# A change to a kernel

A Trainium2 kernel in raw Bass for eight cores. Each change is traced through the code before it is run; then its result is given, and at the end why.

## The inputs

From the reference program:

~~~python
kernel_name = 'mk_prb_d1_jaxref_1024_d9d627'
~~~

The reference program's inputs, by name, type and shape, before any split over the cores:

~~~text
L0_attn_x: float32 [16, 2048, 1024]
L0_attn_Wqkv: float32 [1024, 3072]
L0_attn_bqkv: float32 [3072]
L0_attn_Wproj: float32 [1024, 1024]
L0_attn_bproj: float32 [1024]
L0_attn_mapping: int32 [4096]
L0_ffn_w_gate: float32 [2816, 1024]
L0_ffn_w_up: float32 [2816, 1024]
L0_ffn_w_down: float32 [1024, 2816]
~~~

## The kernel

This version passes the check below. Parts that the changes do not touch are left out, as marked.

~~~python
import numpy as np
import ml_dtypes
import concourse.bass as bass
import concourse.mybir as mybir
from concourse.bass_utils import run_bass_kernel_spmd
from concourse.bass_core_rust import IndirectOffsetOnAxis
from contextlib import ExitStack
F32 = mybir.dt.float32
BF16 = mybir.dt.bfloat16
F16 = mybir.dt.float16
I32 = mybir.dt.int32
U16 = mybir.dt.uint16
U32 = mybir.dt.uint32
I16 = mybir.dt.int16
AF = mybir.ActivationFunctionType
ALU = mybir.AluOpType
AX = mybir.AxisListType
SEQ = 2048
D = 1024
NT = SEQ // 128
NSEQ = 2
H = 16
I3 = 3072
FI = 2816
NKC = D // 128
NIC = FI // 128
SCALE = 0.125
VW = 16 * 65
HU = FI // 2
HB = HU // 128
NB = HU // 16
ROUND1 = 1.5 * 2.0 ** 23
SMALL = 2.0 ** 14
QSCALE = 4.0 * (1.0 - 2.0 ** -22) * SMALL
BITS = 1.5 * 2.0 ** 32
RSQRT_SEED = float(0x5F375A86)
class Sem:
    def __init__(self, handle):
        self.h = handle
        self.v = 0
    def inc(self, inst, n=1):
        inst.then_inc(self.h, n)
        self.v += n
        return self.v
def build_nc():
    nc = bass.Bass("TRN2", target_bir_lowering=False)
    xin = nc.dram_tensor("xin", [NSEQ * SEQ, D], F32, kind="ExternalInput").ap()
    Wqkv = nc.dram_tensor("Wqkv", [D, I3], F32, kind="ExternalInput").ap()
    bqkv = nc.dram_tensor("bqkv", [1, I3], F32, kind="ExternalInput").ap()
    Wproj = nc.dram_tensor("Wproj", [D, D], F32, kind="ExternalInput").ap()
    bproj = nc.dram_tensor("bproj", [1, D], F32, kind="ExternalInput").ap()
    map_cols = nc.dram_tensor("map_cols", [128, 68], I32, kind="ExternalInput").ap()
    row_no = nc.dram_tensor("row_no", [128, 2], F32, kind="ExternalInput").ap()
    wg = nc.dram_tensor("wg", [FI, D], F32, kind="ExternalInput").ap()
    wu = nc.dram_tensor("wu", [FI, D], F32, kind="ExternalInput").ap()
    wd = nc.dram_tensor("wd", [D, FI], F32, kind="ExternalInput").ap()
    ones_in = nc.dram_tensor("ones_in", [1, 128], BF16, kind="ExternalInput").ap()
    ident_in = nc.dram_tensor("ident_in", [128, 128], BF16, kind="ExternalInput").ap()
    bqk_cols = nc.dram_tensor("bqk_cols", [128, 16], F32, kind="ExternalInput").ap()
    out = nc.dram_tensor("out", [NSEQ * SEQ, D], F32, kind="ExternalOutput").ap()
    k_dram = [nc.dram_tensor(f"k_dram{q}", [8 * 128, 512], BF16, kind="Internal").ap() for q in range(NSEQ)]
    v_dram = [nc.dram_tensor(f"v_dram{q}", [9 * 64, VW], BF16, kind="Internal").ap() for q in range(NSEQ)]
    partial_dram = nc.dram_tensor("partial_dram", [NSEQ * SEQ, D], F32, kind="Internal").ap()
    wd_dram = nc.dram_tensor("wd_dram", [D, FI], BF16, kind="Internal").ap()
    with ExitStack() as st:
        sb = lambda n, s, d: st.enter_context(nc.sbuf_tensor(n, s, d))
        mksem = lambda n: Sem(st.enter_context(nc.semaphore(n)))
        NJ = NSEQ * NT
        LNX = 3
# ... lines 70 to 75 left out
        wgqT = sb("wgqT", [128, NKC, FI], BF16)
        wuqT = sb("wuqT", [128, NKC, FI], BF16)
        early = wuqT[:].rearrange("p k n -> p (k n)")
        Wkv = early[:, 0:NKC * 2 * D].rearrange("p (k n) -> p k n", n=2 * D)
        kxT = early[:, 16384:20480].rearrange("p (k t) -> p k t", t=512)
        kst1 = early[:, 20480:22528].rearrange("p (s a k) -> p s a k", a=4, k=64)
        normed = wgqT[:].rearrange("p k n -> p (k n)")
        kst0 = normed[:, 8192:12288].rearrange("p (s a k) -> p s a k", a=8, k=64)
        vst0 = normed[:, 12288:12288 + 4 * VW].rearrange("p (g h c) -> p g h c", g=4, c=65)
        lnk = [normed[:, 2048 * i:2048 * (i + 1)].bitcast(F32) for i in range(4)]
        wdqT = sb("wdqT", [128, NIC, D], BF16)
        KEARLY = 14
        xq01 = sb("xq01", [128, 2 * D], BF16)
        xqT = [xq01[:, D * i:D * (i + 1)].rearrange("p (k t) -> p k t", t=128) for i in range(2)]
        row_r = sb("row_r", [128, 8], F32)
        row_n = sb("row_n", [128, 8], F32)
        blocks = lambda ap: ap.rearrange("p (g s) -> p g s", s=16)
        spread = lambda ap, nb: ap.rearrange("p g -> p g ()").broadcast_to((128, nb, 16))
        col = lambda ap: ap.rearrange("p t -> p t ()")
        st_op = mksem("st_op")
# ... lines 96 to 122 left out
        with ExitStack() as g1:
            g1sb = lambda n, s, d: g1.enter_context(nc.sbuf_tensor(n, s, d))
            g1ps = lambda n, s, d: g1.enter_context(nc.psum_tensor(n, s, d))
# ... lines 126 to 146 left out
            QT = [g1sb(f"QT{i}", [128, 8, 256], BF16) for i in range(2)]
# ... lines 148 to 150 left out
            E = [g1sb(f"E{i}", [128, 1024], BF16) for i in range(2)]
# ... lines 152 to 159 left out
            qidx = g1sb("qidx", [128, 32], I32)
# ... lines 161 to 173 left out
            for r in range(NIC):
                chunks.append((wu, wuqT[:, :, 128 * r:128 * (r + 1)], r, 0, D))
            FIRST_GATE, FIRST_UP = 3 * NKC, 3 * NKC + NIC
            FIRST_X = FIRST_UP + NIC - 5
            chunks[FIRST_X:FIRST_X] = [(xin, xqT[r][:, :, :], r, 0, D) for r in range(2)]
            NCH = len(chunks)
            PRO = 15
            TAIL = 3
            quota = [1 if J in (1, 2, 3, 4, 6, 8, 10, 12, 14, 16, 18) else 2 for J in range(NJ)]
            assert PRO + sum(quota) + TAIL == NCH + 1
            slots_of = lambda J: list(range(PRO + sum(quota[:J]), PRO + sum(quota[:J + 1]))) if J < NJ else []
            tail_slots = list(range(NCH + 1 - TAIL, NCH + 1))
            q_step = lambda J: ((J + 2 + J % 2) // 2, (J + 1) % 2)
            HCH = [(0, 6), (6, 6), (12, 4)]
            PRO_TURNS = [("t", "k", 0, j) for j in range(4)], [("t", "q", 0, j) for j in (0, 1)], [("t", "q", 0, j) for j in (2, 3)]
            turned_at = lambda J: ([("t", "q", (J + 5) // NT, (J + 5) % NT)] if 0 <= J and J + 5 < NJ else []) + \
                                  ([("t", "k", 1, J - 1)] if 1 <= J <= 4 else [])
            kv_at = lambda J: [("k", 1, J - 5)] if 5 <= J <= 8 else [("v", 1, J - 9)] if 9 <= J <= 12 else []
            order = PRO_TURNS[0] + [("k", 0, b) for b in range(4)] + PRO_TURNS[1] + [("v", 0, g) for g in range(4)] + \
                PRO_TURNS[2] + [("q", 0, 0), ("q", 0, 1), ("q", 1, 0), ("t", "q", 0, 4)]
            for J in range(NJ + 2):
                order += turned_at(J)
                if J >= 2:
                    order.append(("p", J - 2))
                if q_step(J)[0] < NJ // 2:
                    order.append(("q",) + q_step(J))
                order += kv_at(J)
                if 1 <= J <= NJ:
                    order.append(("a", J - 1))
            ring = {}
            taken = 0
            for key in order:
                ring[key] = taken
                taken += {"t": 1, "k": 2, "v": 2, "q": 2, "p": 2, "a": 1}[key[0]]
            pieces = [key for key in order if key[0] == "t"]
            kpiece = lambda q, g: pieces.index(("t", "k", q, g))
            qpiece = lambda J: pieces.index(("t", "q", J // NT, J % NT))
            NP = len(pieces)
            assert NP == 2 * 4 + NJ
            rows_of = lambda m: lnk[pieces[m][3]] if pieces[m][1] == "k" else lnx[(NT * pieces[m][2] + pieces[m][3]) % LNX]
            POSH = lambda h: 8 * (h % 2) + h // 2
            cld = mksem("cld")
            wqld, wkvld, wpld = mksem("wqld"), mksem("wkvld"), mksem("wpld")
            idx_a, idx_b, idx_c, idx_d, idx_ready = [mksem("idx_" + n) for n in ("a", "b", "c", "d", "ready")]
            zeroed, zst, ones_done = mksem("zeroed"), mksem("zst"), mksem("ones_done")
            ln_nm, ln_xn, xs_nm = mksem("ln_nm"), mksem("ln_xn"), mksem("xs_nm")
            wl = [mksem(f"wl{i}") for i in range(2)]
            wt = [mksem(f"wt{i}") for i in range(2)]
            w_am, w_sc, w_rc, w_v, w_k, w_vh, w_q, w_out = [
                mksem("w_" + n) for n in ("am", "sc", "rc", "v", "k", "vh", "q", "out")]
            gathk = [mksem(f"gathk{i}") for i in range(4)]
            gathq = [mksem(f"gathq{i}") for i in range(LNX)]
            r_full, r_free = mksem("r_full"), mksem("r_free")
            kvst = mksem("kvst")
            kvg = [mksem(f"kvg{i}") for i in range(3)]
            sc_half, pv_half = mksem("sc_half"), mksem("pv_half")
            sc_done, mx_done, nb_done, e_done, pv_done = [mksem(n) for n in
                                                         ("sc_done", "mx_done", "nb_done", "e_done", "pv_done")]
            ls_done, lr_done, at_done = mksem("ls_done"), mksem("lr_done"), mksem("at_done")
# ... lines 233 to 235 left out
            with nc.Block() as blk:
                @blk.sync
                def _(sync):
                    def w_store(c):
# ... lines 240 to 245 left out
                        if c == FIRST_GATE:
                            sync.wait_ge(ln_xn.h, kpiece(1, 3) + 1)
                            sync.wait_ge(kvst.h, 16 * 5)
                        if c == FIRST_UP:
                            sync.wait_ge(r_full.h, ring[("v", 1, 3)] + 2)
                            sync.wait_ge(kvst.h, 16 * (5 + 6))
                        if c == FIRST_X:
                            sync.wait_ge(ln_xn.h, NP)
                        sync.dma_start_transpose(out=wdst, in_=wcl[c % 2][:, 0:cw]).then_inc(wt[c % 2].h, 16)
                    def wd_early(r):
                        if r == 0:
                            sync.wait_ge(r_full.h, ring[("q", NJ // 2 - 1, 1)] + 2)
                            sync.wait_ge(wt[0].h, 16 * FIRST_GATE // 2)
                            sync.wait_ge(wt[1].h, 16 * FIRST_GATE // 2)
                        sync.dma_start_transpose(out=wdqT[:, 0:KEARLY, 128 * r:128 * (r + 1)],
                                                 in_=wd_dram[128 * r:128 * (r + 1), 0:128 * KEARLY]
                                                 ).then_inc(wdl_early.h, 16)
# ... lines 263 to 275 left out
                    for i, c in enumerate(tail_slots):
                        w_store(c - 1)
                        if i < 2:
                            wd_early(6 + i)
                    sync.wait_ge(wdl_early.h, 16 * NKC)
                    sync.wait_ge(wt[0].h, 16 * ((NCH + 1) // 2))
                    sync.wait_ge(wt[1].h, 16 * (NCH // 2))
                @blk.gpsimd
                def _(gpsimd):
                    def wkv_load(k):
                        gpsimd.dma_start(out=Wkv[:, k, :], in_=Wqkv[128 * k:128 * (k + 1), D:3 * D]).then_inc(wkvld.h, 16)
                    def gather_k(q, j):
                        if q == 1:
                            gpsimd.wait_ge(ln_xn.h, kpiece(0, j) + 1)
                        gpsimd.indirect_dma_start(lnk[j], None, xin[:, :],
                                                  IndirectOffsetOnAxis(kidx[:, 4 * q + j:4 * q + j + 1], 0)).then_inc(gathk[j].h, 16)
                    def gather_q(n):
                        if n >= LNX:
                            gpsimd.wait_ge(ln_xn.h, qpiece(n - LNX) + 1)
                        gpsimd.indirect_dma_start(lnx[n % LNX], None, xin[:, :],
                                                  IndirectOffsetOnAxis(qidx[:, n:n + 1], 0)).then_inc(gathq[n % LNX].h, 16)
                    def gather_kv(J):
                        q, j = J // NT, J % NT
                        if j == 0:
                            gpsimd.wait_ge(kvst.h, 16 * (5 + 6 * q))
                        if J >= 3:
                            gpsimd.wait_ge(pv_done.h, J - 2)
                        for b in range(2):
                            gpsimd.indirect_dma_start(Ks[J % 3][:, b, :], None, k_dram[q][:, :],
                                                      IndirectOffsetOnAxis(kblk[:, 2 * j + b:2 * j + b + 1], 0)
                                                      ).then_inc(kvg[J % 3].h, 16)
                        gpsimd.indirect_dma_start(Vs[J % 3][:, :], None, v_dram[q][:, :],
                                                  IndirectOffsetOnAxis(vblk[:, j:j + 1], 0)).then_inc(kvg[J % 3].h, 16)
                    for k in range(2):
                        wkv_load(k)
                    gpsimd.wait_ge(idx_ready.h, 6)
                    for j in range(4):
                        gather_k(0, j)
                    for k in range(2, NKC):
                        wkv_load(k)
                    gpsimd.dma_start(out=bv_bf[:], in_=bqkv[:, 2 * D:3 * D]).then_inc(wkvld.h, 16)
                    for n in range(3):
                        gather_q(n)
                    gpsimd.memset(vst[:], 0.0).then_inc(zeroed.h, 1)
                    gpsimd.wait_ge(zeroed.h, 1)
                    for q in range(NSEQ):
                        gpsimd.dma_start(out=v_dram[q][512:576, :],
                                         in_=vst[0:64].rearrange("p h c -> p (h c)")).then_inc(zst.h, 16)
                    for k in range(NKC):
                        gpsimd.dma_start(out=Wq[:, k, :], in_=Wqkv[128 * k:128 * (k + 1), 0:D]).then_inc(wqld.h, 16)
                    gpsimd.wait_ge(zst.h, 16 * NSEQ)
                    gpsimd.memset(vst[:, :, 64:65], 1.0).then_inc(ones_done.h, 1)
                    gpsimd.memset(vst0[:, :, :, 64:65], 1.0).then_inc(ones_done.h, 1)
                    for n in range(3, 5):
                        gather_q(n)
                    for k in range(NKC):
                        gpsimd.dma_start(out=Wproj_sb[:, k, :], in_=Wproj[128 * k:128 * (k + 1), :]).then_inc(wpld.h, 16)
                    gpsimd.dma_start(out=bproj_bf[:], in_=bproj[:, :]).then_inc(wpld.h, 16)
                    for j in range(4):
                        gather_k(1, j)
                    for n in range(5, 8):
                        gather_q(n)
                    gather_kv(0)
                    gather_kv(1)
                    for J in range(NJ):
                        if J + 8 < NJ:
                            gather_q(J + 8)
                        if J + 2 < NJ:
                            gather_kv(J + 2)
                @blk.tensor
                def _(tensor):
                    use = [0]
                    def bank():
                        n = use[0]
                        if n >= 3:
                            tensor.wait_ge(r_free.h, n - 2)
                        use[0] = n + 1
                        return psR[n % 3]
                    def turn(key, src):
                        assert use[0] == ring[key]
                        ps = bank()[:].bitcast(BF16)
                        mm = None
                        for k in range(NKC):
                            mm = tensor.transpose(ps[:, 128 * k:128 * (k + 1)], src[:, 128 * k:128 * (k + 1)], ident[:])
                        mm.then_inc(r_full.h, 1)
                    def turn_piece(m):
                        tensor.wait_ge(ln_xn.h, m + 1)
                        turn(pieces[m], xg[m % 2])
                    def turn_at(J):
                        tensor.wait_ge(at_done.h, J + 1)
                        turn(("a", J), at[:])
                    def k_blocks(q, b):
                        if b == 0:
                            tensor.wait_ge(r_free.h, ring[("t", "k", q, 3)] + 1)
                        assert use[0] == ring[("k", q, b)]
                        for a in (2 * b, 2 * b + 1):
                            ps = bank()
                            mm = None
                            for k in range(NKC):
                                mm = tensor.matmul(ps[:], Wkv[:, k, 128 * a:128 * (a + 1)], kxT[:, k, :],
                                                   start=(k == 0), stop=(k == NKC - 1))
                            mm.then_inc(r_full.h, 1)
                    def v_rows(q, g):
                        assert use[0] == ring[("v", q, g)]
                        for oc in range(2):
                            ps = bank()
                            for k in range(NKC):
                                tensor.matmul(ps[:], kxT[:, k, 128 * g:128 * (g + 1)],
                                              Wkv[:, k, D + 512 * oc:D + 512 * (oc + 1)], start=(k == 0), stop=False)
                            tensor.matmul(ps[:], ones_bf[0:1, :], bv_bf[0:1, 512 * oc:512 * (oc + 1)],
                                          start=False, stop=True).then_inc(r_full.h, 1)
                    def q_half(g, half):
                        src = xgT[g % 2]
                        if half == 0:
                            for j in (2 * g, 2 * g + 1):
                                tensor.wait_ge(r_free.h, ring[pieces[qpiece(j)]] + 1)
                        assert use[0] == ring[("q", g, half)]
                        for b in range(2 * half, 2 * half + 2):
                            ps = bank()
                            mm = None
                            for a in range(2):
                                for k in range(NKC):
                                    mm = tensor.matmul(ps[:, 256 * a:256 * (a + 1)],
                                                       Wq[:, k, 128 * (2 * b + a):128 * (2 * b + a + 1)],
                                                       src[:, k, :], start=(k == 0), stop=(k == NKC - 1))
                            mm.then_inc(r_full.h, 1)
                    def scores(J, par):
                        g = J // 2
                        if par == 0:
                            tensor.wait_ge(r_free.h, ring[("q", g, 1)] + 2)
                            tensor.wait_ge(kvg[J % 3].h, 48 * (J // 3 + 1))
                            if J >= 1:
                                tensor.wait_ge(e_half.h, J)
                        else:
                            tensor.wait_ge(sc_half.h, J + 1)
                            if J >= 1:
                                tensor.wait_ge(e_done.h, J)
                        p0 = 64 * par
                        mm = None
                        for a in range(8):
                            for b in range(2):
                                c0 = 128 * (J % 2) + 64 * b
                                mm = tensor.matmul(psS[64 * b:64 * b + 64, 64 * (8 * par + a):64 * (8 * par + a + 1)],
                                                   Ks[J % 3][p0:p0 + 64, b, 64 * a:64 * (a + 1)],
                                                   QT[g % 2][p0:p0 + 64, a, c0:c0 + 64], start=True, stop=True)
                        mm.then_inc((sc_half if par == 0 else sc_done).h, 1)
                    def pv(J, b):
                        if b == 0:
# ... lines 424 to 428 left out
                        p0 = 64 * b
                        mm = None
                        for h in range(H):
                            c0 = 512 * (h // 6) + 65 * (h % 6)
                            mm = tensor.matmul(psP[p0:p0 + 64, c0:c0 + 65], E[J % 2][p0:p0 + 64, 64 * POSH(h):64 * (POSH(h) + 1)],
                                               Vs[J % 3][p0:p0 + 64, 65 * h:65 * (h + 1)], start=True, stop=True)
                        mm.then_inc((pv_half if b == 0 else pv_done).h, 1)
                    def proj(J, oc):
                        if oc == 0:
                            tensor.wait_ge(r_free.h, ring[("a", J)] + 1)
                            assert use[0] == ring[("p", J)]
                        ps = bank()
                        for k in range(NKC):
                            tensor.matmul(ps[:], atT[:, k, :], Wproj_sb[:, k, 512 * oc:512 * (oc + 1)],
                                          start=(k == 0), stop=False)
                        tensor.matmul(ps[:], ones_bf[0:1, :], bproj_bf[0:1, 512 * oc:512 * (oc + 1)],
                                      start=False, stop=True).then_inc(r_full.h, 1)
                    tensor.wait_ge(cld.h, 16 * 5)
                    tensor.wait_ge(wkvld.h, 16 * (NKC + 1))
                    for j in range(4):
                        turn_piece(kpiece(0, j))
                    for b in range(4):
                        k_blocks(0, b)
                    for n in (0, 1):
                        turn_piece(qpiece(n))
                    for g in range(4):
                        v_rows(0, g)
                    for n in (2, 3):
                        turn_piece(qpiece(n))
                    tensor.wait_ge(wqld.h, 16 * NKC)
                    q_half(0, 0)
                    q_half(0, 1)
                    q_half(1, 0)
                    turn_piece(qpiece(4))
                    tensor.wait_ge(wpld.h, 16 * (NKC + 1))
                    scores(0, 0)
                    scores(0, 1)
                    for J in range(NJ + 2):
                        for key in turned_at(J):
                            turn_piece(pieces.index(key))
                        if 0 <= J - 2 < NJ:
                            proj(J - 2, 0)
                            proj(J - 2, 1)
                        if J + 1 < NJ:
                            scores(J + 1, 0)
                        if q_step(J)[0] < NJ // 2:
                            q_half(*q_step(J))
                        if J + 1 < NJ:
                            scores(J + 1, 1)
                        for kind, q, b in kv_at(J):
                            (k_blocks if kind == "k" else v_rows)(q, b)
                        if 1 <= J <= NJ:
                            turn_at(J - 1)
                        if J < NJ:
                            pv(J, 0)
                            pv(J, 1)
                @blk.scalar
                def _(scal):
                    def w_load(c):
                        wsrc, wdst, r, c0, cw = chunks[c]
                        if c >= 2:
                            scal.wait_ge(w_k.h, c - 1)
                        scal.dma_start(out=wrow[c % 2][:, 0:cw],
                                       in_=wsrc[128 * r:128 * (r + 1), c0:c0 + cw]).then_inc(wl[c % 2].h, 16)
                    def x_norm(c):
                        r = c - FIRST_X
                        scal.wait_ge(xs_nm.h, r + 1)
                        w_n.inc(scal.activation(wrow[c % 2][:], wrow[c % 2][:], AF.Identity,
                                                bias=row_n[:, r:r + 1], scale=row_r[:, r:r + 1]))
                    def w_pass(c):
                        if c >= NCH:
                            return
                        cw = chunks[c][4]
                        scal.wait_ge(w_v.h, c + 1)
                        w_k.inc(scal.activation(wki[c % 2][:, 0:cw], wrow[c % 2][:, 0:cw], AF.Copy,
                                                scale=QSCALE, bias=-0.5))
                        scal.wait_ge(w_k.h, c + 1)
                        if c >= 2:
                            scal.wait_ge(wt[c % 2].h, 16 * (c // 2))
                        w_vh.inc(scal.activation(wcl[c % 2][:, 0:cw].bitcast(F16), wki[c % 2][:, 0:cw], AF.Copy,
                                                 scale=0.25 / SMALL, bias=0.125 / SMALL))
                        if c + 2 < NCH:
                            w_load(c + 2)
                        if FIRST_X <= c + 1 < FIRST_X + 2:
                            x_norm(c + 1)
                    def ln_apply(m):
                        scal.wait_ge(ln_nm.h, m // 2 + 1)
                        if m >= 2:
                            scal.wait_ge(r_full.h, ring[pieces[m - 2]] + 1)
                        ln_xn.inc(scal.activation(xg[m % 2], rows_of(m), AF.Identity,
                                                  bias=row_n[:, m % 8:m % 8 + 1], scale=row_r[:, m % 8:m % 8 + 1]))
                    def turned(key):
                        scal.wait_ge(r_full.h, ring[key] + 1)
                        return psR[ring[key] % 3][:].bitcast(BF16).rearrange("p (k t) -> p k t", t=128)
                    def piece_evac(m):
                        key = pieces[m]
                        _, kind, q, j = key
                        if kind == "k":
                            dst = kxT[:, :, 128 * j:128 * (j + 1)]
                            if q == 1 and j == 0:
                                scal.wait_ge(r_full.h, ring[("v", 0, 3)] + 2)
                        else:
                            g = (NT * q + j) // 2
                            dst = xgT[g % 2][:, :, 128 * (j % 2):128 * (j % 2 + 1)]
                            if g >= 2:
                                scal.wait_ge(r_full.h, ring[("q", g - 2, 1)] + 2)
                        scal.copy(dst, turned(key)).then_inc(r_free.h, 1)
                    def at_evac(J):
                        if J >= 1:
                            scal.wait_ge(r_full.h, ring[("p", J - 1)] + 2)
                        scal.copy(atT[:], turned(("a", J))).then_inc(r_free.h, 1)
                    def k_evac(q, b):
# ... lines 541 to 543 left out
                        for i in range(2):
                            a = 2 * b + i
                            dst = kst0[:, :, a, :] if q == 0 else kst1[:, :, a % 4, :]
                            scal.wait_ge(r_full.h, n + i + 1)
                            scal.activation(dst, psR[(n + i) % 3][:].rearrange("p (s k) -> p s k", k=64),
                                            AF.Identity, bias=bqk[:, 8 + a:9 + a]).then_inc(r_free.h, 1)
# ... lines 550 to 558 left out
                    def v_evac(q, g):
# ... lines 560 to 565 left out
                        for oc in range(2):
                            scal.wait_ge(r_full.h, n + oc + 1)
                            scal.copy(dst[:, 8 * oc:8 * (oc + 1), 0:64],
                                      psR[(n + oc) % 3][:].rearrange("p (h d) -> p h d", d=64)).then_inc(r_free.h, 1)
                        scal.wait_ge(r_free.h, n + 2)
                        scal.dma_start(out=v_dram[q][128 * g:128 * (g + 1), :],
                                       in_=dst.rearrange("p h c -> p (h c)")).then_inc(kvst.h, 16)
                    def q_evac(g, half):
                        n = ring[("q", g, half)]
                        if half == 0 and g >= 2:
                            scal.wait_ge(sc_done.h, 2 * (g - 1))
                        for i in range(2):
                            b = 2 * half + i
                            scal.wait_ge(r_full.h, n + i + 1)
                            for a in range(2 * b, 2 * b + 2):
                                ev = scal.activation(QT[g % 2][:, a, :], psR[(n + i) % 3][:, 256 * (a % 2):256 * (a % 2 + 1)],
                                                     AF.Identity, bias=bqk[:, a:a + 1])
                            ev.then_inc(r_free.h, 1)
                    def exps(J):
                        scal.wait_ge(nb_done.h, J + 1)
                        if J >= 2:
                            scal.wait_ge(pv_done.h, J - 1)
                        for half, full in ((0, e_half), (1, e_done)):
                            for h in range(8 * half, 8 * half + 8):
                                ev = scal.activation(E[J % 2][:, 64 * h:64 * (h + 1)], psS[:, 64 * h:64 * (h + 1)],
                                                     AF.Exp, scale=SCALE, bias=nb_s[J % 2][:, h:h + 1])
                            ev.then_inc(full.h, 1)
                    def proj_evac(J):
                        n = ring[("p", J)]
                        if J >= 1:
                            scal.wait_ge(pst.h, 16 * J)
                        for oc in range(2):
                            scal.wait_ge(r_full.h, n + oc + 1)
                            scal.copy(po[:, 512 * oc:512 * (oc + 1)], psR[(n + oc) % 3][:]).then_inc(r_free.h, 1)
                        scal.wait_ge(r_free.h, n + 2)
                        scal.dma_start(out=partial_dram[128 * J:128 * (J + 1), :], in_=po[:]).then_inc(pst.h, 16)
# ... lines 602 to 626 left out
                    v_evac(0, 1)
                    w_pass(7)
                    v_evac(0, 2)
                    v_evac(0, 3)
                    w_pass(8)
                    piece_evac(qpiece(2))
                    piece_evac(qpiece(3))
                    ln_apply(qpiece(4))
                    ln_apply(qpiece(5))
                    w_pass(9)
                    q_evac(0, 0)
                    w_pass(10)
                    q_evac(0, 1)
                    w_pass(11)
                    q_evac(1, 0)
                    piece_evac(qpiece(4))
                    for c in range(12, PRO):
                        w_pass(c)
                    for J in range(NJ + 2):
                        slots = slots_of(J)
                        if J < NJ:
                            exps(J)
                        for key in turned_at(J):
                            piece_evac(pieces.index(key))
                        for c in slots[0:1]:
                            w_pass(c)
                        if 0 <= J - 2 < NJ - 1:
                            proj_evac(J - 2)
                        for key in turned_at(J + 1):
                            ln_apply(pieces.index(key))
                        if q_step(J)[0] < NJ // 2:
                            q_evac(*q_step(J))
                        for kind, q, b in kv_at(J):
                            (k_evac if kind == "k" else v_evac)(q, b)
                        if 1 <= J <= NJ:
                            at_evac(J - 1)
                        for c in slots[1:]:
                            w_pass(c)
                        if J == NJ:
                            w_pass(tail_slots[0])
                            proj_evac(NJ - 1)
                            for c in tail_slots[1:]:
# ... lines 669 to 671 left out
                def _(vec):
                    def slot(c):
                        pre, post = c < NCH, 1 <= c <= NCH
                        b = c - 1
                        if pre:
                            cw = chunks[c][4]
                            nb = cw // 16
                            v = wrow[c % 2][:, 0:cw]
                            am, rs, sc = wam[c % 2][:, 0:nb], wrs[c % 2][:, 0:nb], wsc[c % 2][:, 0:nb]
                        if post:
                            pw = chunks[b][4]
                            pb = pw // 16
                            w = wcl[b % 2][:, 0:pw]
                        if pre:
                            if FIRST_X <= c < FIRST_X + 2:
                                x_stats(c)
                                vec.wait_ge(w_n.h, c - FIRST_X + 1)
                            else:
                                vec.wait_ge(wl[c % 2].h, 16 * (c // 2 + 1))
                            w_am.inc(vec.tensor_reduce(am, blocks(v), AX.X, ALU.max, apply_absolute_value=True))
                        if post:
                            vec.wait_ge(w_vh.h, b + 1)
                            w_q.inc(vec.tensor_scalar(w.bitcast(U16), w.bitcast(U16), BITS, BITS, ALU.add, ALU.subtract))
                        if pre:
                            vec.wait_ge(w_am.h, c + 1)
                            w_sc.inc(vec.tensor_scalar(sc, am, SMALL / 6.0, SMALL * 1e-12, ALU.mult, ALU.max))
                        if pre:
                            vec.wait_ge(w_sc.h, c + 1)
                            w_rc.inc(vec.reciprocal(rs, sc))
                        if pre:
                            vec.wait_ge(w_rc.h, c + 1)
                            w_v.inc(vec.tensor_tensor(blocks(v), blocks(v), spread(rs, nb), ALU.mult))
                        if post:
                            vec.wait_ge(w_q.h, b + 1)
                            w_out.inc(vec.tensor_tensor(blocks(w), blocks(w.bitcast(F16)), spread(wsc[b % 2][:, 0:pb], pb), ALU.mult))
                    def ln_batch(i):
                        for m in (2 * i, 2 * i + 1):
                            _, kind, q, j = pieces[m]
                            if kind == "k":
                                vec.wait_ge(gathk[j].h, 16 * (q + 1))
                            else:
                                vec.wait_ge(gathq[(NT * q + j) % LNX].h, 16 * ((NT * q + j) // LNX + 1))
                        if i >= 4:
                            vec.wait_ge(ln_xn.h, 2 * (i - 3))
                        c0 = 2 * i % 8
                        ln_nm.inc(row_stats(vec, [rows_of(2 * i), rows_of(2 * i + 1)], 2,
                                            row_r[:, c0:c0 + 2], row_n[:, c0:c0 + 2]))
                    def x_stats(c):
                        r = c - FIRST_X
                        vec.wait_ge(wl[c % 2].h, 16 * (c // 2 + 1))
                        vec.wait_ge(ln_xn.h, NP)
                        xs_nm.inc(row_stats(vec, [wrow[c % 2][:]], 3, row_r[:, r:r + 1], row_n[:, r:r + 1]))
                    batches_at = lambda J: [m // 2 for m in map(pieces.index, turned_at(J)) if m % 2 == 0]
                    def colmax(J):
                        vec.wait_ge(sc_done.h, J + 1)
                        mx_done.inc(vec.tensor_reduce(mx_s[J % 2][:], psS[:].rearrange("p (h q) -> p h q", q=64),
                                                      AX.X, ALU.max))
                        vec.wait_ge(mx_done.h, J + 1)
                        if J >= 2:
                            vec.wait_ge(e_done.h, J - 1)
                        nb_done.inc(vec.tensor_single_scalar(nb_s[J % 2][:], mx_s[J % 2][:], -SCALE, ALU.mult))
                    def norm(J):
                        vec.wait_ge(pv_done.h, J + 1)
                        for c, (h0, nh) in enumerate(HCH):
                            ls_done.inc(vec.tensor_scalar_add(
                                ls[:, h0:h0 + nh].rearrange("p h -> p h ()"),
                                psP[:, 512 * c:512 * c + 65 * nh].rearrange("p (h c) -> p h c", c=65)[:, :, 64:65],
                                1e-6))
                        vec.wait_ge(ls_done.h, 3 * (J + 1))
                        lr_done.inc(vec.reciprocal(lr[:], ls[:]))
                        vec.wait_ge(lr_done.h, J + 1)
                        if J >= 1:
                            vec.wait_ge(r_full.h, ring[("a", J - 1)] + 1)
                        for c, (h0, nh) in enumerate(HCH):
                            mul = vec.scalar_tensor_tensor(
                                at[:, 64 * h0:64 * (h0 + nh)].rearrange("p (h d) -> p h d", d=64),
                                psP[:, 512 * c:512 * c + 65 * nh].rearrange("p (h c) -> p h c", c=65)[:, :, 0:64],
                                ucol[:, J % NT:J % NT + 1],
                                lr[:, h0:h0 + nh].rearrange("p h -> p h ()").broadcast_to((128, nh, 64)),
                                ALU.mult, ALU.mult)
                        mul.then_inc(at_done.h, 1)
# ... lines 753 to 788 left out
                    slot(5)
                    ln_batch(3)
                    slot(6)
                    slot(7)
                    ln_batch(4)
                    for c in range(8, PRO):
                        slot(c)
                    for i in batches_at(1):
                        ln_batch(i)
                    for J in range(NJ + 1):
                        slots = slots_of(J)
                        if J < NJ:
                            colmax(J)
                        for c in slots[0:1]:
                            slot(c)
                        if J >= 1:
                            norm(J - 1)
                        for c in slots[1:]:
                            slot(c)
                        for i in batches_at(J + 2):
                            ln_batch(i)
                    for c in tail_slots:
                        slot(c)
        with ExitStack() as g2:
            g2sb = lambda n, s, d: g2.enter_context(nc.sbuf_tensor(n, s, d))
            g2ps = lambda n, s, d: g2.enter_context(nc.psum_tensor(n, s, d))
# ... lines 815 to 833 left out
            NTT = NSEQ * NT
            NU = 2 * NTT
            UCH = [(0, 512), (512, 512), (1024, 384)]
# ... lines 837 to 851 left out
            with nc.Block() as blk:
# ... lines 853 to 892 left out
                @blk.gpsimd
                def _(gpsimd):
                    for r in range(NTT):
                        gpsimd.wait_ge(pld[r % 2].h, 16 * (r // 2 + 1))
                        gpsimd.dma_start(out=pp[r % 2][:], in_=xin[128 * r:128 * (r + 1), :],
                                         accum_op=ALU.add).then_inc(pacc[r % 2].h, 16)
                @blk.tensor
                def _(tensor):
                    for s in range(NU + 3):
# ... lines 902 to 923 left out
                        if u >= 0:
                            r, half = u // 2, u % 2
                            if u == 0:
                                tensor.wait_ge(wdl.h, 16 * NKC)
                            tensor.wait_ge(hqt[u % 3].h, 16 * (u // 3 + 1))
                            if half == 0 and r >= 1:
# ... lines 930 to 1075 left out
~~~

## The check

Each version is built for the chip and then run in the instruction-level simulator with its race detector on. The run must end, and the outputs must be finite and agree with the reference within bounds. A version can fail by a data race, a semaphore race, a deadlock, NaN or inf, wrong values, a read of memory that it has not written, or a refusal by the build. The simulator fills memory that was never written with NaN and refuses most reads of bytes that still belong to an earlier tile.

## Change 1, to the kernel above

~~~diff
--- before.py
+++ after.py
@@ -82,6 +82,7 @@
         normed = wgqT[:].rearrange("p k n -> p (k n)")
         kst0 = normed[:, 8192:12288].rearrange("p (s a k) -> p s a k", a=8, k=64)
         vst0 = normed[:, 12288:12288 + 4 * VW].rearrange("p (g h c) -> p g h c", g=4, c=65)
+        lny = [normed[:, 16448 + 2048 * i:16448 + 2048 * (i + 1)].bitcast(F32) for i in range(2)]
         lnk = [normed[:, 2048 * i:2048 * (i + 1)].bitcast(F32) for i in range(4)]
         wdqT = sb("wdqT", [128, NIC, D], BF16)
         KEARLY = 14
@@ -177,9 +178,9 @@
             FIRST_X = FIRST_UP + NIC - 5
             chunks[FIRST_X:FIRST_X] = [(xin, xqT[r][:, :, :], r, 0, D) for r in range(2)]
             NCH = len(chunks)
-            PRO = 15
+            PRO = 11
             TAIL = 3
-            quota = [1 if J in (1, 2, 3, 4, 6, 8, 10, 12, 14, 16, 18) else 2 for J in range(NJ)]
+            quota = [1 if J in (1, 2, 3, 4, 6, 8, 10) else 2 for J in range(NJ)]
             assert PRO + sum(quota) + TAIL == NCH + 1
             slots_of = lambda J: list(range(PRO + sum(quota[:J]), PRO + sum(quota[:J + 1]))) if J < NJ else []
             tail_slots = list(range(NCH + 1 - TAIL, NCH + 1))
@@ -192,12 +193,11 @@
             order = PRO_TURNS[0] + [("k", 0, b) for b in range(4)] + PRO_TURNS[1] + [("v", 0, g) for g in range(4)] + \
                 PRO_TURNS[2] + [("q", 0, 0), ("q", 0, 1), ("q", 1, 0), ("t", "q", 0, 4)]
             for J in range(NJ + 2):
-                order += turned_at(J)
                 if J >= 2:
                     order.append(("p", J - 2))
                 if q_step(J)[0] < NJ // 2:
                     order.append(("q",) + q_step(J))
-                order += kv_at(J)
+                order += turned_at(J) + kv_at(J)
                 if 1 <= J <= NJ:
                     order.append(("a", J - 1))
             ring = {}
@@ -210,7 +210,11 @@
             qpiece = lambda J: pieces.index(("t", "q", J // NT, J % NT))
             NP = len(pieces)
             assert NP == 2 * 4 + NJ
-            rows_of = lambda m: lnk[pieces[m][3]] if pieces[m][1] == "k" else lnx[(NT * pieces[m][2] + pieces[m][3]) % LNX]
+            q_buf = lambda n: lny[n - 3] if n in (3, 4) else lnx[n % 3 if n < 3 else (n - 5) % 3]
+            q_sem = lambda n: (gathy[n - 3], 16) if n in (3, 4) else \
+                (gathq[n], 16) if n < 3 else (gathq[(n - 5) % 3], 16 * ((n - 5) // 3 + 2))
+            q_prev = lambda n: n - 3 if n >= 8 else n - 5
+            rows_of = lambda m: lnk[pieces[m][3]] if pieces[m][1] == "k" else q_buf(NT * pieces[m][2] + pieces[m][3])
             POSH = lambda h: 8 * (h % 2) + h // 2
             cld = mksem("cld")
             wqld, wkvld, wpld = mksem("wqld"), mksem("wkvld"), mksem("wpld")
@@ -223,6 +227,7 @@
                 mksem("w_" + n) for n in ("am", "sc", "rc", "v", "k", "vh", "q", "out")]
             gathk = [mksem(f"gathk{i}") for i in range(4)]
             gathq = [mksem(f"gathq{i}") for i in range(LNX)]
+            gathy = [mksem(f"gathy{i}") for i in range(2)]
             r_full, r_free = mksem("r_full"), mksem("r_free")
             kvst = mksem("kvst")
             kvg = [mksem(f"kvg{i}") for i in range(3)]
@@ -290,10 +295,10 @@
                         gpsimd.indirect_dma_start(lnk[j], None, xin[:, :],
                                                   IndirectOffsetOnAxis(kidx[:, 4 * q + j:4 * q + j + 1], 0)).then_inc(gathk[j].h, 16)
                     def gather_q(n):
-                        if n >= LNX:
-                            gpsimd.wait_ge(ln_xn.h, qpiece(n - LNX) + 1)
-                        gpsimd.indirect_dma_start(lnx[n % LNX], None, xin[:, :],
-                                                  IndirectOffsetOnAxis(qidx[:, n:n + 1], 0)).then_inc(gathq[n % LNX].h, 16)
+                        if n >= 5:
+                            gpsimd.wait_ge(ln_xn.h, qpiece(q_prev(n)) + 1)
+                        gpsimd.indirect_dma_start(q_buf(n), None, xin[:, :],
+                                                  IndirectOffsetOnAxis(qidx[:, n:n + 1], 0)).then_inc(q_sem(n)[0].h, 16)
                     def gather_kv(J):
                         q, j = J // NT, J % NT
                         if j == 0:
@@ -314,7 +319,7 @@
                     for k in range(2, NKC):
                         wkv_load(k)
                     gpsimd.dma_start(out=bv_bf[:], in_=bqkv[:, 2 * D:3 * D]).then_inc(wkvld.h, 16)
-                    for n in range(3):
+                    for n in range(5):
                         gather_q(n)
                     gpsimd.memset(vst[:], 0.0).then_inc(zeroed.h, 1)
                     gpsimd.wait_ge(zeroed.h, 1)
@@ -326,17 +331,17 @@
                     gpsimd.wait_ge(zst.h, 16 * NSEQ)
                     gpsimd.memset(vst[:, :, 64:65], 1.0).then_inc(ones_done.h, 1)
                     gpsimd.memset(vst0[:, :, :, 64:65], 1.0).then_inc(ones_done.h, 1)
-                    for n in range(3, 5):
+                    for n in range(5, 8):
                         gather_q(n)
+                    for j in range(2):
+                        gather_k(1, j)
+                    gather_kv(0)
+                    gather_kv(1)
                     for k in range(NKC):
                         gpsimd.dma_start(out=Wproj_sb[:, k, :], in_=Wproj[128 * k:128 * (k + 1), :]).then_inc(wpld.h, 16)
                     gpsimd.dma_start(out=bproj_bf[:], in_=bproj[:, :]).then_inc(wpld.h, 16)
-                    for j in range(4):
+                    for j in range(2, 4):
                         gather_k(1, j)
-                    for n in range(5, 8):
-                        gather_q(n)
-                    gather_kv(0)
-                    gather_kv(1)
                     for J in range(NJ):
                         if J + 8 < NJ:
                             gather_q(J + 8)
@@ -384,21 +389,21 @@
                                               Wkv[:, k, D + 512 * oc:D + 512 * (oc + 1)], start=(k == 0), stop=False)
                             tensor.matmul(ps[:], ones_bf[0:1, :], bv_bf[0:1, 512 * oc:512 * (oc + 1)],
                                           start=False, stop=True).then_inc(r_full.h, 1)
-                    def q_half(g, half):
+                    def q_bank(g, half, i):
                         src = xgT[g % 2]
-                        if half == 0:
+                        if half == 0 and i == 0:
                             for j in (2 * g, 2 * g + 1):
                                 tensor.wait_ge(r_free.h, ring[pieces[qpiece(j)]] + 1)
-                        assert use[0] == ring[("q", g, half)]
-                        for b in range(2 * half, 2 * half + 2):
-                            ps = bank()
-                            mm = None
-                            for a in range(2):
-                                for k in range(NKC):
-                                    mm = tensor.matmul(ps[:, 256 * a:256 * (a + 1)],
-                                                       Wq[:, k, 128 * (2 * b + a):128 * (2 * b + a + 1)],
-                                                       src[:, k, :], start=(k == 0), stop=(k == NKC - 1))
-                            mm.then_inc(r_full.h, 1)
+                        assert use[0] == ring[("q", g, half)] + i
+                        b = 2 * half + i
+                        ps = bank()
+                        mm = None
+                        for a in range(2):
+                            for k in range(NKC):
+                                mm = tensor.matmul(ps[:, 256 * a:256 * (a + 1)],
+                                                   Wq[:, k, 128 * (2 * b + a):128 * (2 * b + a + 1)],
+                                                   src[:, k, :], start=(k == 0), stop=(k == NKC - 1))
+                        mm.then_inc(r_full.h, 1)
                     def scores(J, par):
                         g = J // 2
                         if par == 0:
@@ -434,6 +439,8 @@
                                                Vs[J % 3][p0:p0 + 64, 65 * h:65 * (h + 1)], start=True, stop=True)
                         mm.then_inc((pv_half if b == 0 else pv_done).h, 1)
                     def proj(J, oc):
+                        if J == 0 and oc == 0:
+                            tensor.wait_ge(wpld.h, 16 * (NKC + 1))
                         if oc == 0:
                             tensor.wait_ge(r_free.h, ring[("a", J)] + 1)
                             assert use[0] == ring[("p", J)]
@@ -456,25 +463,26 @@
                     for n in (2, 3):
                         turn_piece(qpiece(n))
                     tensor.wait_ge(wqld.h, 16 * NKC)
-                    q_half(0, 0)
-                    q_half(0, 1)
-                    q_half(1, 0)
+                    for g, half in ((0, 0), (0, 1), (1, 0)):
+                        q_bank(g, half, 0)
+                        q_bank(g, half, 1)
                     turn_piece(qpiece(4))
-                    tensor.wait_ge(wpld.h, 16 * (NKC + 1))
                     scores(0, 0)
                     scores(0, 1)
                     for J in range(NJ + 2):
-                        for key in turned_at(J):
-                            turn_piece(pieces.index(key))
                         if 0 <= J - 2 < NJ:
                             proj(J - 2, 0)
                             proj(J - 2, 1)
                         if J + 1 < NJ:
                             scores(J + 1, 0)
                         if q_step(J)[0] < NJ // 2:
-                            q_half(*q_step(J))
+                            q_bank(*q_step(J), 0)
                         if J + 1 < NJ:
                             scores(J + 1, 1)
+                        if q_step(J)[0] < NJ // 2:
+                            q_bank(*q_step(J), 1)
+                        for key in turned_at(J):
+                            turn_piece(pieces.index(key))
                         for kind, q, b in kv_at(J):
                             (k_blocks if kind == "k" else v_rows)(q, b)
                         if 1 <= J <= NJ:
@@ -632,30 +640,26 @@
                     piece_evac(qpiece(2))
                     piece_evac(qpiece(3))
                     ln_apply(qpiece(4))
-                    ln_apply(qpiece(5))
+                    q_evac(0, 0)
                     w_pass(9)
-                    q_evac(0, 0)
+                    q_evac(0, 1)
                     w_pass(10)
-                    q_evac(0, 1)
-                    w_pass(11)
                     q_evac(1, 0)
                     piece_evac(qpiece(4))
-                    for c in range(12, PRO):
-                        w_pass(c)
                     for J in range(NJ + 2):
                         slots = slots_of(J)
                         if J < NJ:
                             exps(J)
-                        for key in turned_at(J):
-                            piece_evac(pieces.index(key))
                         for c in slots[0:1]:
                             w_pass(c)
                         if 0 <= J - 2 < NJ - 1:
                             proj_evac(J - 2)
-                        for key in turned_at(J + 1):
+                        for key in turned_at(J):
                             ln_apply(pieces.index(key))
                         if q_step(J)[0] < NJ // 2:
                             q_evac(*q_step(J))
+                        for key in turned_at(J):
+                            piece_evac(pieces.index(key))
                         for kind, q, b in kv_at(J):
                             (k_evac if kind == "k" else v_evac)(q, b)
                         if 1 <= J <= NJ:
@@ -710,7 +714,7 @@
                             if kind == "k":
                                 vec.wait_ge(gathk[j].h, 16 * (q + 1))
                             else:
-                                vec.wait_ge(gathq[(NT * q + j) % LNX].h, 16 * ((NT * q + j) // LNX + 1))
+                                vec.wait_ge(q_sem(NT * q + j)[0].h, q_sem(NT * q + j)[1])
                         if i >= 4:
                             vec.wait_ge(ln_xn.h, 2 * (i - 3))
                         c0 = 2 * i % 8
@@ -793,8 +797,6 @@
                     ln_batch(4)
                     for c in range(8, PRO):
                         slot(c)
-                    for i in batches_at(1):
-                        ln_batch(i)
                     for J in range(NJ + 1):
                         slots = slots_of(J)
                         if J < NJ:
@@ -805,7 +807,7 @@
                             norm(J - 1)
                         for c in slots[1:]:
                             slot(c)
-                        for i in batches_at(J + 2):
+                        for i in batches_at(J + 1):
                             ln_batch(i)
                     for c in tail_slots:
                         slot(c)
~~~

### Trace

1. The hunks in order.
- `lny`: two F32 views of `normed` (`wgqT`) from element 16448.
- `PRO` 15 to 11, and a new `quota`.
- `order`: `turned_at(J)` moves behind p and q.
- `q_buf`, `q_sem`, `q_prev`, `rows_of`: q rows 3 and 4 go to `lny`.
- `gathy`: two semaphores.
- `gather_q` and the gpsimd prologue: five early gathers, K/V gathers ahead of the Wproj loads.
- Tensor: `q_half` becomes `q_bank`, the `wpld` wait moves into `proj`, turns move later.
- Scalar: prologue passes, and `ln_apply(J)` in place of `J+1`.
- Vector: gather waits, and `batches_at(J+1)` in place of `J+2`.

2. Space for `lny`. `wgqT` holds 8·2816 = 22528 elements per partition. `vst0` ends at 12288+4·1040 = 16448. The views cover 16448..18496 and 18496..20544, inside the tensor, each 1024 F32. The start is 32896 bytes, a multiple of 4. `lnk` ends at 8192 and `kst0` at 12288. No allocation grows. Views in left-out lines cannot be checked.

3. Who overwrites `lny`? The gate transposes do, behind `sync.wait_ge(ln_xn.h, kpiece(1, 3) + 1)`. Pieces number k0..3 = 0..3, q0..3 = 4..7, q4 = 8, q5 = 9, q6 = 10, k(1,0) = 11, and on to k(1,3) = 17. The wait is for 18, while q4's `ln_apply` makes 9. The vector statistics precede it through `ln_nm`. Closed.

4. Slot arithmetic. NCH = 24+44+2 = 70. The ones in `quota` number 7, the twos 25, sum 57; 11+57+3 = 71. The assertion holds. J=0 takes 11,12; J=1 13; J=4 16; J=9 23,24; J=11 starts at 26; J=21 at 46; J=29 takes 62,63. From J=19 on the mapping equals the earlier one, so the X chunks and the tail stay on the same J. The prologue now ends at `slot(10)` and `w_pass(10)` on both engines. The sync loop that walks the stores is left out.

5. Buffers for q rows. q0,1,2 use `lnx[0..2]` at count 16; q3,4 use `lny` with `gathy` at 16; q5 uses `lnx[0]` at 16·(0+2)=32; q8 `lnx[0]` at 48; q31 gives (26)%3=2, `lnx[2]`, at 16·(8+2)=160. `q_prev(5)=0`, `q_prev(7)=2`, `q_prev(8)=5`: each names the last owner of its buffer. Each gather waits for `ln_xn` of that owner, which follows `ln_nm`, which follows the full 16 of the earlier gather. So no two DMAs in flight share a counter, the condition that the Trainium skill sets for DMA semaphores ("DMA: Bandwidth & Descriptors").

6. Ring order. New order per J is p(J-2), q, turned, kv, a(J-1). Tensor runs `proj`, `q_bank 0`, `q_bank 1`, turns, kv, `turn_at`; `scores` takes no ring bank. Scalar runs `proj_evac`, `q_evac`, `piece_evac`, kv, `at_evac`. These agree, so the `r_free` counts name the right banks. At J=32 it is p(30), a(31), then `proj_evac(31)` after the loop body's special case. `assert use[0] == ring[("q", g, half)] + i` holds for i = 0 and 1.

7. Is a q projection now ahead of its input? q(g,0) runs at J=2g-3 and needs pieces 2g and 2g+1; the latter is turned at J=2g-4. For g=2, q4 is turned in the prologue, q5 at J=0, and q(2,0) runs at J=1. For g=15, J=27 against J=26 for q31. The wait on `r_free` for both pieces remains. The reuse of `xgT` is held by `scal.wait_ge(r_full.h, ring[("q", g - 2, 1)] + 2)`, which names an earlier iteration's work.

8. Batches. `ln_batch(4)` covers pieces 8 and 9 in the prologue, so `ln_apply(9)` in scalar J=0 has statistics. Batch 5 (10,11) runs at vector J=0 for scalar J=1; batch 8 at J=3 for J=4; batch 9 (18,19) at vector J=4 for scalar J=5. The last, batch 19 (38,39), runs at vector J=24 for scalar J=25. Piece 39 at J=26 is in it. None is lost or doubled.

9. `xg` and statistics columns. `ln_apply(m)` waits for the turn of m-2: m=11 at J=1 waits for piece 9, turned at J=0; m=13 waits for piece 11, turned at J=1. No wait inside an iteration points at its own later turn. Batch i waits for `ln_xn` 2(i-3), which frees columns 2i%8.

10. Could the later `ln_apply` close a cycle through gpsimd? Scores(J+1,0) needs `gather_kv(J+1)`, issued in gpsimd iteration J-1 after `gather_q(J+7)`, which waits for `ln_xn` of q(J+4). That piece is applied in scalar iteration J-1, before tensor J is needed. Its batch needs at most q(J+5), gathered in gpsimd iteration J-3 behind `ln_xn` of q(J+2), scalar J-3. First trip: `gather_q(8)` waits for 10, met by scalar J=0 after `exps(0)` and `w_pass(11)`; neither needs `gather_kv(2)`. Middle, batch 9 needs q11: gpsimd iteration 3 waits for 15, scalar J=3. Acyclic.

11. Split q banks. `q_bank(...,1)` follows `scores(J+1,1)`, which waits for `e_done` J+1, produced by `exps(J)` at the head of scalar J. Scalar reaches `q_evac` later, so it waits harmlessly. The turn waits for `ln_apply`, which is placed before `q_evac`. QT reuse keeps `sc_done` 2(g-1), made in tensor iteration 2g-4, before q(g,0).

12. Gpsimd prologue. `gather_q(5..7)` waits for `ln_xn` 5, 6, 7, after Wq loads and both `ones_done` memsets were issued. Applications 4..7 lie in left-out scalar lines, before the printed `ln_apply(qpiece(4))`. `gather_k(1,j)` keeps its wait. `gather_kv(0)` waits for `kvst` 80, fed by scalar evacuations that need nothing behind it. The first Wproj reader is `proj(0,0)`, covered by the moved wait for 16·9; later readers follow on the tensor engine.

13. Up and gate stores. c=24 comes around J=9 and c=46 around J=21, later than k(1,3) at J=4 and v(1,3) at J=12. Their waits are unchanged and satisfiable.

14. Weighing. No printed line yields an unordered access, a cycle or a wrong bank. The riskiest new access is the write of `lny` inside `wgqT`; `sync.wait_ge(ln_xn.h, kpiece(1, 3) + 1)` closes its later overwrite. The remaining risk is in left-out lines that could alias that region or fix the old prologue length. The forecast is a pass.

Verdict before the run: it passes the check (chance of passing: 87 in 100).

### Result

The version passed the check. It also gave the right result on a Trainium2 chip.

## Why change 1 passed

A near version deadlocked:

~~~text
DeadlockException: Deadlock detected!
simulate(): machine quiescent with 5 timeline(s) still parked — deadlock:
  Core 0: PE waits for ACT, ACT waits for PE.
  Core 0: PE is stuck at I-1165 (EventSemaphore, just before kernel.py:364): r_free (Sem138) is 34 and must be >= 35. ACT I-5969 (Activation, kernel.py:589) would add 1, but comes 5 instructions after I-5964, where ACT is stuck; 197 more instructions would add to it.
  Core 0: ACT is stuck at I-5964 (EventSemaphore, just before kernel.py:526): r_full (Sem137) is 37 and must be >= 38. PE I-1173 (Matmult, kernel.py:364) would add 1, but comes 8 instructions after I-1165, where PE is stuck; 194 more instructions would add to it.
[cut]
~~~

From that version to this one:

~~~diff
--- before.py
+++ after.py
@@ -641,5 +641,4 @@
                     piece_evac(qpiece(3))
                     ln_apply(qpiece(4))
-                    ln_apply(qpiece(5))
                     q_evac(0, 0)
                     w_pass(9)
@@ -656,5 +655,5 @@
                         if 0 <= J - 2 < NJ - 1:
                             proj_evac(J - 2)
-                        for key in turned_at(J + 1):
+                        for key in turned_at(J):
                             ln_apply(pieces.index(key))
                         if q_step(J)[0] < NJ // 2:
@@ -799,6 +798,4 @@
                     for c in range(8, PRO):
                         slot(c)
-                    for i in batches_at(1):
-                        ln_batch(i)
                     for J in range(NJ + 1):
                         slots = slots_of(J)
@@ -811,5 +808,5 @@
                         for c in slots[1:]:
                             slot(c)
-                        for i in batches_at(J + 2):
+                        for i in batches_at(J + 1):
                             ln_batch(i)
                     for c in tail_slots:
~~~

The riskiest place is the turns' move behind the q banks. `ln_apply(m)` waits for the turn of piece m-2 and stands before `q_evac`. The deciding rule comes from the code: `bank()` for ring index n waits for `r_free` n-2, so the first turn behind the two q banks needs neither of them evacuated, but a second turn needs the evacuation of the first q bank.

By the printed `order`, q(2,0) takes ring 34 and 35, q6 takes 36 and k(1,0), piece 11, takes 37. In the near version ACT at J=1 applied `turned_at(J + 1)`, pieces 12 and 13, before `q_evac(2, 0)`. `ln_apply(13)` waits for `r_full` 38, the turn of piece 11. PE can start that turn only at `r_free` 35, the evacuation of ring 34, which ACT issues later. The message shows these values: `r_full` 37 of 38, `r_free` 34 of 35. That I-5964 is `ln_apply(13)` is inferred from the counts.

Here `for key in turned_at(J):` before `ln_apply` keeps it right. Pieces 12 and 13 are applied at J=2, and piece 11 is turned and evacuated at J=1. `batches_at(J + 1)` supplies their statistics at vector J=1. In the old kernel the turns stood ahead of the q banks in `order` and on PE, and `piece_evac` ahead of `ln_apply`, so the early application was safe.

The trace in hindsight. Step 9 decided it: "m=13 waits for piece 11, turned at J=1", a whole iteration before its application at J=2. Step 11 adds that `ln_apply` stands before `q_evac`, though neither step joins this to the `r_free` n-2 limit that closed the near version's cycle. Recounted and right: the 57 quota slots, the `q_sem` counts up to 160, batches 5, 8, 9 and 19, and the `gather_q` waits for 10 and 15. Steps 2, 4 and 12 leaned on left-out lines (other views of `wgqT`, the sync loop, applications 4 to 7); the pass settles those doubts for the checker, and the chip gave the right result.

To carry over. When work that takes ring banks moves behind other bank users on the producer, check each wait of the evacuating engine for a fill that needs an evacuation it issues later; with work applied an iteration ahead, test the iterations that hold two pieces.
